# A change to a kernel

A Trainium2 kernel in raw Bass. Each change is traced through the code before it is run; then its result is given, and at the end why.

## The inputs

The reference program's inputs, by name, type and shape:

~~~text
x: float32 [16, 112, 256]
ctx_1024: float32 [16, 375, 256]
fside_BxSxS2_0: float32 [16, 112, 375]
mask_BxSxS2_ik1: int32 [16, 112, 375]
g_xattn: float32 [1]
g_ffn: float32 [1]
L0_xattn_wq_k: float32 [256, 256]
L0_xattn_wq_b: float32 [256]
L0_xattn_wk_k: float32 [256, 256]
L0_xattn_wk_b: float32 [256]
L0_xattn_wv_k: float32 [256, 256]
L0_xattn_wv_b: float32 [256]
L0_xattn_wo_k: float32 [256, 256]
L0_xattn_wo_b: float32 [256]
L0_ffn_norm_weight: float32 [256]
L0_ffn_router_w: float32 [8, 256]
L0_ffn_sw1: float32 [256, 1024]
L0_ffn_sb1: float32 [1024]
L0_ffn_sw2: float32 [1024, 256]
L0_ffn_sb2: float32 [256]
L0_ffn_ew1: float32 [8, 256, 1024]
L0_ffn_eb1: float32 [8, 1024]
L0_ffn_ew2: float32 [8, 1024, 256]
L0_ffn_eb2: float32 [8, 256]
~~~

## The kernel

This version passes the check below. Parts that the changes do not touch are left out, as marked.

~~~python
from contextlib import ExitStack
import concourse.bass as bass
from concourse import mybir
F32, F16, I32 = mybir.dt.float32, mybir.dt.float16, mybir.dt.int32
ALU = mybir.AluOpType
ACT = mybir.ActivationFunctionType
AX = mybir.AxisListType
P = 128
B, S, D = 16, 112, 256
S2, H = 375, 16
DH = D // H
T = B * S
NT = T // P
NTP = 8
KC = 3
KP = S2 // KC
ND = D // P
E, F = 8, 1024
NF = F // P
W2_CUTS = 4
TILE = 256
ST = T // TILE
RT = (2 * T + E * (TILE - 1)) // TILE
# ... lines 24 to 32 stand in the diff
BIAS_TILES = 2
LEAD = 3
ZEROS = B - 2
QB = 4
QC = B // QB
Q_TILES = [range(-(-c * QB * S // P), -(-(c + 1) * QB * S // P)) for c in range(QC)]
W_ORDER = (1, 0, 2, 3)
HI, LO = 0, 1
PASSES = ((HI, HI), (HI, LO), (LO, HI))
QUAD = 4
ORDER = [h + d for h in range(0, H, 2 * QUAD) for d in (0, 2, 4, 6, 1, 3, 5, 7)]
SLOT = 64
STACK = 3 * DH
PAIR = SLOT + STACK
# ... lines 47 to 53 stand in the diff
                   sw1, sb1, sw2, sb2, ew1, eb1, ew2, eb2, out):
    x_rows = x.rearrange("b s d -> (b s) d")
    out_rows = out.rearrange("b s d -> (b s) d")
# ... lines 57 to 63 stand in the diff
        def sem(name):
            return st.enter_context(nc.semaphore(name))
        x_sb = sb("x_sb", [P, NT, D], F32)
        xnT = sb("xnT", [P, 2, ND, T], F16)
        oT = xnT
        x2T = xnT
# ... lines 70 to 76 stand in the diff
        qb = qb_words.bitcast(F16).rearrange("p (a j e t) -> p a j e t", a=2, j=H // 2, e=2)
# ... lines 78 to 84 stand in the diff
        kT = sb("kT", [P, 2, ND, S2], F16)
        ctx_in = sb("ctx_in", [KP, 2, KC, D], F32)
        ctx_pair = sb("ctx_pair", [KP, 2, KC, D], F16)
        ctxT = sb("ctxT", [P, 2, ND, S2P], F16)
        mask_in = sb("mask_in", [S, 2, S2], I32)
        neg = sb("neg", [S, 2, S2], F32)
        gp_in = sb("gp_in", [S, 2, S2], F32)
        gpT = sb("gpT", [KP, 2, KC, S], F32)
        probs_all = sb("probs", [P, PROBS * S2], F32)
        probs = probs_all[0:S].rearrange("p (n k) -> p n k", n=PROBS)
        xin = probs_all[:, :].bitcast(F16)[:, 0:TILE // P * RW].rearrange("p (a c) -> p a c", c=RW)
        xT = probs_all[:, :].bitcast(F16)[:, TILE // P * RW:TILE // P * RW + 2 * ND * TILE].rearrange("p (k n) -> p k n", n=TILE)
        negmax = sb("negmax", [S, 2, H], F32)
        rowsum = sb("rowsum", [S, 2, H], F32)
        rinv = sb("rinv", [S, H], F32)
        rrow = sb("rrow", [S, H, DH], F32)
        rT = sb("rT", [P, ND, S], F32)
        o32 = sb("o32", [P, ND, S], F32)
        wpair = sb("wpair", [P, 4, 2, ND, D], F16)
        bcol_in = sb("bcol_in", [4, P], F32)
        bcol = sb("bcol", [P, 4], F32)
        BV_ROWS = (0, 32)
        bv_in = sb("bv_in", [BV_ROWS[1] + 1, D], F32)
        bv_high = sb("bv_high", [BV_ROWS[1] + 1, D], F16)
        bv_rows = sb("bv_rows", [P, D], F16)
        bv_ones = sb("bv_ones", [P, P], F16)
# ... lines 111 to 116 left out
        routerT = sb("routerT", [P, 2, ND, E], F16)
        gates = sb("gates", [P, 2], F32)
        ident = sb("ident", [P, P], F32)
        ident16 = sb("ident16", [P, P], F16)
        tri = sb("tri", [P, P], F16)
        ones16 = sb("ones16", [P, P], F16)
        stats = sb("stats", [P, NT, 6], F32)
        mv = sb("mv", [P, NT, 2], F32)
        nrm = sb("nrm", [P, 8, NT], F32)
        rt = sb("rt", [P, 6, NT, E], F32)
        order = sb("order", [P, E], F32)
        before = sb("before", [P, 2, NTP + NT, E], F32)
        top = sb("top", [P, 10, NT], F32)
        count16 = sb("count16", [P, 3, NT, E], F16)
        est = sb("est", [P, 6, E + E], F32)
# ... lines 132 to 138 stand in the diff
        w2s = sb("w2s", [P, NF, D], F32)
        wstage = w2s[:, :, :].rearrange("p (n c) d -> p n c d", n=4)
        b1_in = w1s[0:E + 1, 0]
        w1 = sb("w1", [P, 2, 2, ND, F], F16)
        w2 = sb("w2", [P, 2, 2, NF, D], F16)
        PAD = 2 * DH
        values_pad = [w[0:KP, 1].rearrange("p a n c -> p (a n c)").bitcast(F32)[:, 0:KC * (H + 1) * PAD].rearrange(
            "p (c n) -> p c n", c=KC) for w in (w1, w2)]
        xn = w1[:, 0].rearrange("p a c f -> p (a c f)").bitcast(F32).rearrange("p (i d) -> p i d", d=D)
        NX = 2 * ND * F // 2 // D
        y_sb = sb("y_sb", [P, TILE // P, D], F32)
        zero = y_sb[:, :, :].rearrange("p a d -> p (a d)").bitcast(F16)
        ps = st.enter_context(nc.psum_tensor("ps", [P, 8, 512], F32))
        SC, PT, OB, PR = (0, 1), (2, 3), (4, 5), (6, 7)
        in_x, in_w = [sem(f"in_x{n}") for n in range(2)], [sem(f"in_wa{n}") for n in range(4)]
        in_small, in_bias = sem("in_small"), sem("in_bias")
        in_ctx = [sem(f"in_ctx{p}") for p in range(2)]
        in_mask = [sem(f"in_mask{p}") for p in range(2)]
        in_gp = [sem(f"in_gp{p}") for p in range(2)]
        consts = sem("consts")
        dve_step, act_step = sem("dve_step"), sem("act_step")
        dve_ask, act_ask, act_gave = sem("dve_ask"), sem("act_ask"), sem("act_gave")
        w_hi, w_lo = sem("w_hi"), sem("w_lo")
        small_T, small_out = sem("small_T"), sem("small_out")
        xn_made, xn_T, xn_hi, xn_lo = sem("xn_made"), sem("xn_T"), sem("xn_hi"), sem("xn_lo")
# ... lines 164 to 179 left out
        n2_T, n2_Ts, rl_mm = sem("n2_T"), sem("n2_Ts"), sem("rl_mm")
        z_done = sem("z_done")
        gap_zero, pad_zero, sent_zero, sum_zero = sem("gap_zero"), sem("pad_zero"), sem("sent_zero"), sem("sum_zero")
        cnt_made, rank_mm, slot_made, tiles_made, scattered = (
            sem("cnt_made"), sem("rank_mm"), sem("slot_made"), sem("tiles_made"), sem("scattered"))
        in_w1, in_w2 = sem("in_w1"), sem("in_w2")
        in_b2 = sem("in_b2")
        w1_hi, w1_lo, w2_hi, w2_lo = sem("w1_hi"), sem("w1_lo"), sem("w2_hi"), sem("w2_lo")
        x_in = sem("x_in")
        xT_mm, xT_made = sem("xT_mm"), sem("xT_made")
# ... lines 190 to 197 stand in the diff
            return ps[0:rows, n, 0:cols]
        POOL_HEADS = (2, 6, 8, 12)
        NPOOL, NDVE = len(POOL_HEADS), H - len(POOL_HEADS)
        def by_pool(n):
            return sum(m <= n for m in POOL_HEADS)
        def by_dve(n):
            return n + 1 - by_pool(n)
        def turned_ctx(k):
            return ps[:, PR[k], 0:KC * P].bitcast(F16).rearrange("p (a c n) -> p a c n", a=2, c=KC)
        def turned_sums(p):
            return ps[:, OB[p], 256:256 + ND * S].rearrange("p (c q) -> p c q", c=ND)
        @block.sync
        def _(sp):
            half = NT // 2
            w_of = (wq, wk, wv, wo)
            def load_x(n):
                rows = slice(n * half * P, (n + 1) * half * P)
                sp.dma_start(x_sb[:, n * half:(n + 1) * half], x_rows[rows].rearrange("(i p) d -> p i d", p=P)).then_inc(in_x[n], 16)
            def load_attention_weights(n):
                sp.dma_start(wstage[:, n], w_of[n].rearrange("(c p) n -> p c n", p=P)).then_inc(in_w[n], 16)
            def load_context(b, p):
                sp.dma_start(ctx_in[:, p], ctx[bass.ds(b, 1)].rearrange("a (c p) d -> p (a c) d", p=KP)).then_inc(in_ctx[p], 16)
            def load_mask(b, p):
                sp.dma_start(mask_in[:, p], mask[bass.ds(b, 1)].rearrange("a q k -> q (a k)")).then_inc(in_mask[p], 16)
            def load_group_prob(b, p):
                sp.dma_start(gp_in[:, p], gp[bass.ds(b, 1)].rearrange("a q k -> q (a k)")).then_inc(in_gp[p], 16)
# ... lines 224 to 234 left out
            smalls = [(bv_in[0:1], bv.rearrange("(a n) -> a n", a=1)), (bv_in[32:33], bv.rearrange("(a n) -> a n", a=1)),
# ... lines 236 to 239 left out
                      (gates[:, 0:1], g_xattn.partition_broadcast(P)),
                      (gates[:, 1:2], g_ffn.partition_broadcast(P)),
# ... lines 242 to 247 left out
            def restack_keys(b, p):
                for m in range(ND):
                    high, low = sp.compute_val(7 * b + 3 + m), sp.compute_val(2 * b + 1 + m)
# ... lines 251 to 253 left out
                    heads = k_scratch[bass.ds(b, 1), m * H // ND:(m + 1) * H // ND].rearrange("a h r k -> (a h) r k")
# ... lines 255 to 257 left out
                    for par in range(2):
                        lo, pairs = par * SLOT, slice(m * H // 2 // ND, (m + 1) * H // 2 // ND)
# ... lines 260 to 270 left out
            def store_queries(c):
                cols = slice(c * QB * S, (c + 1) * QB * S)
                sp.wait_ge(q_hi, ND * (c + 1))
                sp.wait_ge(q_lo, ND * (c + 1))
                for m in range(ND):
                    for n, a in enumerate(Q_PARTS):
                        sp.dma_start(q_scratch[m * H // ND:(m + 1) * H // ND, n * DH:(n + 1) * DH, cols], qT[:, a, m, cols]).then_inc(q_out[c], 16)
            def load_queries(b, p):
                for par in range(2):
                    sp.dma_start(qb[par * SLOT:par * SLOT + STACK, p, :, par, 0:S],
                                 q_scratch[:, :, bass.ds(b * S, S)].rearrange("(j e) r t -> e r j t", e=2)[par]).then_inc(q_in[p], 16)
            store_queries(0)
            sp.wait_ge(q_out[0], 96)
            load_queries(0, 0)
            sp.wait_ge(sent_zero, 1)
            def send_zeros(t):
                sp.dma_start(x_sent[bass.ds(t * ZT * TILE, ZT * TILE)].rearrange("(a p) c -> p a c", p=P),
                             zero[:, 0:RW].unsqueeze(1).to_broadcast([P, ZT * TILE // P, RW])).then_inc(z_done, 16)
            def next_sides(t, p):
                next_t = sp.compute_val(t + 1)
                sp.wait_ge(in_x[0], 16)
                sp.wait_ge(ctx_lo, next_t)
                sp.wait_ge(neg_made, next_t)
                load_context(t + 2, p)
                load_mask(t + 2, p)
            def step(t, p, more=True):
                if not (isinstance(t, int) and t == 0):
                    turned, used, scored = sp.compute_val(7 * t), sp.compute_val(NPOOL * t), sp.compute_val(H * t)
                    sp.wait_ge(in_x[0], 16)
                    sp.wait_ge(prep_mm, turned)
                    sp.wait_ge(gp_times, used)
# ... lines 302 to 326 left out
                step(2 * i + 1, 1)
                step(2 * i + 2, 0)
            send_zeros(B - 3)
            step(B - 3, 1, False)
            step(B - 2, 0, False)
            sp.wait_ge(w1_lo, 1)
            sp.wait_ge(w2_lo, 1)
            load_weights(0)
            sp.wait_ge(av_made, H // QUAD * B + AT_FREE)
            sp.dma_start(b2_bc, eb2.partition_broadcast(P)).then_inc(in_b2, 16)
# ... lines 337 to 342 stand in the diff
            end = sp.value_load(tile_of[0:1, E:E + 1], min_val=E, max_val=RT)
# ... lines 344 to 358 stand in the diff
            pool.wait_ge(consts, 1)
            pool.affine_select(out=ident[:, :], in_=ident[:, :], compare_op=ALU.not_equal, fill=1.0,
                               base=0, pattern=[[-1, P]], channel_multiplier=1).then_inc(consts, 1)
            pool.wait_ge(consts, 2)
            pool.tensor_copy(ident16[:, :], ident[:, :]).then_inc(consts, 1)
            pool.memset(ones16[:, :], 1.0).then_inc(consts, 1)
            pool.wait_ge(consts, 4)
            pool.memset(kst_all[32:64].bitcast(F32), 0.0).then_inc(gap_zero, 1)
            pool.wait_ge(gap_zero, 1)
# ... lines 368 to 375 left out
            def make_neg(b, p, n):
                loaded = pool.compute_val(16 * n)
                pool.wait_ge(consts, 4)
                pool.wait_ge(in_mask[p], loaded)
                pool.tensor_scalar(neg[:, p], mask_in[:, p], 1.0e9, -1.0e9, ALU.mult, ALU.add).then_inc(neg_made, 1)
            def context_high(b, p, n, turned, chunks):
                loaded = pool.compute_val(16 * n)
# ... lines 383 to 387 left out
            def context_low(b, p):
                now = pool.compute_val(KC * b + KC)
# ... lines 390 to 392 left out
            context_high(0, 0, 1, None, slice(0, KC))
# ... lines 394 to 396 left out
                pool.memset(w[:, 1].rearrange("p a n c -> p (a n c)").bitcast(F32), 0.0).then_inc(pad_zero, 1)
            context_high(1, 1, 1, ND, slice(0, KC))
            context_low(1, 1)
            pool.memset(zero, 0.0).then_inc(sent_zero, 1)
            pool.memset(tri[:, :], 0.0).then_inc(consts, 1)
            pool.wait_ge(consts, 5)
            pool.affine_select(out=tri[:, :], in_=tri[:, :], compare_op=ALU.is_ge, fill=1.0,
                               base=0, pattern=[[-1, P]], channel_multiplier=1).then_inc(consts, 1)
            for e in range(E):
# ... lines 406 to 412 stand in the diff
                pool.wait_ge(consts, 4)
                if loaded is not None:
                    loaded = pool.compute_val(16 * loaded)
                    pool.wait_ge(in_gp[p], loaded)
                pool.wait_ge(exp_made, now)
                pool.tensor_tensor(probs[:, n % PROBS], probs[:, n % PROBS], gp_in[:, p], ALU.mult).then_inc(gp_times, 1)
            def step(t, p, own, ahead, more=True, last=False):
                if more:
                    turned = pool.compute_val(7 * t + 9)
                    context_high(t + 2, p, own + 1, turned, slice(0, 2))
                for k, n in enumerate(POOL_HEADS):
                    times_group_prob(t, n, p, own if k == 0 else None)
                    if k == 0 and more:
                        context_high(t + 2, p, own + 1, turned, slice(2, KC))
                    if k == 0 and not last:
                        done = pool.compute_val(H * t + SC_FREE)
# ... lines 429 to 433 left out
                    if not more:
                        first = (k + (len(POOL_HEADS) if last else 0)) * BIAS_TILES
                        if first < NT:
                            tiles = slice(first, min(first + BIAS_TILES, NT))
                            pool.tensor_tensor(x_sb[:, tiles], x_sb[:, tiles],
                                               bo_bc[:, :].unsqueeze(1).to_broadcast([P, tiles.stop - first, D]), ALU.add).then_inc(resid, 1)
# ... lines 440 to 449 left out
            pool.wait_ge(w1_hi, 1)
            pool.tensor_tensor(w1[:, 0, LO], w1s[:, :, :], w1[:, 0, HI], ALU.subtract).then_inc(w1_lo, 1)
            pool.wait_ge(w2_hi, 1)
            pool.tensor_tensor(w2[:, 0, LO], w2s[:, :, :], w2[:, 0, HI], ALU.subtract).then_inc(w2_lo, 1)
            def split_down(n, p):
                pool.wait_ge(in_w2, 16 * n + 16)
                for k in range(W2_CUTS):
                    cut = slice(k * NF // W2_CUTS, (k + 1) * NF // W2_CUTS)
                    pool.tensor_copy(w2[:, p, HI, cut], w2s[:, cut]).then_inc(w2_hi, 1)
# ... lines 459 to 465 stand in the diff
            for i in range(NT):
                for j in range(2):
                    pool.indirect_dma_start(x_sent[:, :], bass.IndirectOffsetOnAxis(ap=slots[:, j, i:i + 1], axis=0),
# ... lines 469 to 474 stand in the diff
                end = pool.value_load(tile_of[0:1, e + 1:e + 2], min_val=e + 1, max_val=RT)
                if e + 1 < E:
                    turned = pool.compute_val(NF // 2 * first + NF // 2 * (ST + 1))
                    pool.wait_ge(consts, 4)
# ... lines 479 to 490 stand in the diff
        @block.scalar
        def _(act):
            def weights_high(n):
                act.wait_ge(in_w[n], 16)
                act.activation(wpair[:, n, HI], wstage[:, n], ACT.Copy, scale=0.25 if n == 0 else 1.0).then_inc(w_hi, 1)
            def turned_high(tiles):
                for i in tiles:
                    act.wait_ge(xn_T, i + 1)
                    act.activation(xnT[:, HI, :, i * P:(i + 1) * P], bank(i % 4, P, D).rearrange("p (c t) -> p c t", c=ND),
# ... lines 500 to 531 left out
            def split_out(t):
                act.wait_ge(o_read, t + 1 + O_FREE)
                act.activation(oT[:, HI, :, bass.ds(t * S, S)], o32[:, :, :], ACT.Copy).then_inc(oT_hi, 1)
            weights_high(W_ORDER[0])
            act.wait_ge(small_T, 1)
            act.activation(bcol[:, 0:2], bank(PR[0], P, 4)[:, 0:2], ACT.Copy, scale=0.25).then_inc(small_out, 1)
            act.activation(bcol[:, 2:4], bank(PR[0], P, 4)[:, 2:4], ACT.Copy).then_inc(small_out, 1)
            weights_high(W_ORDER[1])
            act.wait_ge(dve_ask, 1)
            act.activation(nrm[:, 1], nrm[:, 0], ACT.Sqrt).then_inc(act_gave, 1)
# ... lines 542 to 561 left out
            act.activation(gates[:, :], gates[:, :], ACT.Tanh).then_inc(act_gave, 1)
# ... lines 563 to 567 left out
            def step(t, p, first=False, t_next=True, t_after=True):
                act.wait_ge(rr_made, t + 1)
                for n in range(H):
                    act.wait_ge(sc_read, 16 * t + n + 1 + SC_FREE)
                    act.activation(probs[:, n % PROBS], probs[:, n % PROBS], ACT.Exp, bias=negmax[:, p, n:n + 1], scale=-1.0,
# ... lines 573 to 597 left out
            act.wait_ge(dve_ask, 2)
            act.activation(nrm[:, 1], nrm[:, 0], ACT.Sqrt).then_inc(act_gave, 1)
            def turned(i):
                act.wait_ge(n2_T, i + 1)
                act.activation(x2T[:, :, :, i * P:(i + 1) * P].rearrange("p a c t -> p (a c) t"),
                               ps[:, i % 4, 0:D].bitcast(F16).rearrange("p (c t) -> p c t", t=P), ACT.Copy).then_inc(n2_Ts, 1)
            act.wait_ge(root_made, 1)
            for i in range(NT):
                act.wait_ge(n2_made, i + 1)
                act.activation(xpair[:, i, 0:D], xn2[:, i], ACT.Copy, scale=nrm[:, 2, i:i + 1]).then_inc(n2_hi, 1)
# ... lines 608 to 611 left out
            def split_high(n, p):
                act.wait_ge(in_w1, 16 * n + 16)
                act.activation(w1[:, p, HI], w1s[:, :, :], ACT.Copy).then_inc(w1_hi, 1)
            def activate(i, e):
                for f in range(NF):
                    act.wait_ge(h_mm, NF * i + (f | 1) + 1)
                    act.activation(hid32[:, f], ps[:, f // 2 % 4, f % 2 * TILE:(f % 2 + 1) * TILE], ACT.Relu,
                                   bias=b1[:, f, e:e + 1]).then_inc(h_relu, 1)
            def take_tile(r):
                act.wait_ge(xT_mm, r + 1)
                act.activation(xT[:, :, :], ps[:, 6, 0:2 * TILE].bitcast(F16).rearrange("p (c t) -> p c t", c=2 * ND),
                               ACT.Copy).then_inc(xT_made, 1)
# ... lines 624 to 634 stand in the diff
            act.wait_ge(tiles_made, 1)
            for e in range(E):
                first = act.value_load(tile_of[0:1, e:e + 1], min_val=e, max_val=RT)
                end = act.value_load(tile_of[0:1, e + 1:e + 2], min_val=e + 1, max_val=RT)
                if e + 1 < E:
                    split_high(e + 2, e % 2)
                with act.Fori(first, end) as r:
                    activate(r + ST, e)
                    take_tile(r + 1)
                    taken = act.compute_val(r + 2)
# ... lines 645 to 647 left out
            loaded = act.compute_val(end * 16 + 32)
            act.wait_ge(consts, 3)
            act.wait_ge(x_in, loaded)
        @block.tensor
        def _(pe):
# ... lines 653 to 655 left out
            def turn_x(tiles):
                for i in tiles:
# ... lines 658 to 853 left out
            for i in range(NT):
# ... lines 855 to 858 left out
                for c in range(2 * ND):
                    mm = pe.transpose(ps[:, i % 4, 0:D].bitcast(F16)[:, c * P:(c + 1) * P], xpair[:, i, c * P:(c + 1) * P], ident16[:, :])
# ... lines 861 to 865 left out
            def turn_tile(r):
                pe.wait_ge(x_in, 16 * r + 16)
                for a in range(TILE // P):
                    for c in range(2 * ND):
                        mm = pe.transpose(ps[:, 6, 0:2 * TILE].bitcast(F16)[:, c * TILE + a * P:c * TILE + (a + 1) * P],
                                          xin[:, a, c * P:(c + 1) * P], ident16[:, :])
                mm.then_inc(xT_mm, 1)
            def hidden(p, rows):
                for f in range(NF):
                    parts = [(w, a, k) for k in range(ND) for w, a in PASSES]
                    for j, (w, a, k) in enumerate(parts):
                        mm = pe.matmul(ps[:, f // 2 % 4, f % 2 * TILE:(f % 2 + 1) * TILE], w1[:, p, w, k, f * P:(f + 1) * P],
                                       rows(a, k), start=(j == 0), stop=(j == len(parts) - 1))
                    mm.then_inc(h_mm, 1)
            def results(i, p):
                for a in range(TILE // P):
                    pe.wait_ge(y_made, 2 * i + a + 1)
# ... lines 883 to 889 left out
            def shared_tile(i):
                hidden(0, lambda a, k: x2T[:, a, k, bass.ds(i * TILE, TILE)])
                if isinstance(i, int) and i == 0:
                    rank_pairs()
                if isinstance(i, int) and i == ST - 1:
# ... lines 895 to 906 left out
            with pe.Fori(1, ST - 1) as i:
                shared_tile(i)
            shared_tile(ST - 1)
            pe.wait_ge(tiles_made, 1)
            for e in range(E):
# ... lines 912 to 915 left out
                with pe.Fori(first, end) as r:
# ... lines 917 to 920 left out
                    results(r + ST, p)
        @block.vector
        def _(dve):
            steps = [0]
            def then(ins):
                steps[0] += 1
                ins.then_inc(dve_step, 1)
                dve.wait_ge(dve_step, steps[0])
            def inverse_root(gave):
                dve.wait_ge(act_gave, gave)
                then(dve.reciprocal(nrm[:, 3], nrm[:, 1]))
                then(dve.tensor_tensor(nrm[:, 3], nrm[:, 3], nrm[:, 0], ALU.mult))
                then(dve.tensor_tensor(nrm[:, 3], nrm[:, 3], nrm[:, 1], ALU.add))
                then(dve.tensor_scalar(nrm[:, 3], nrm[:, 3], 0.5, None, ALU.mult))
                then(dve.reciprocal(nrm[:, 2], nrm[:, 3]))
            for i in range(NT):
                if i % (NT // 2) == 0:
                    dve.wait_ge(in_x[i // (NT // 2)], 16)
                last = dve.bn_stats(stats[:, i], x_sb[:, i])
            then(last)
            for i in range(NT):
                last = dve.bn_aggr(mv[:, i], stats[:, i])
            then(last)
            dve.tensor_scalar(nrm[:, 0], mv[:, :, 1], LN_EPS, None, ALU.add).then_inc(dve_ask, 1)
            def weights_low(n):
                dve.wait_ge(w_hi, W_ORDER.index(n) + 1)
                if n == 0:
                    dve.scalar_tensor_tensor(wpair[:, 0, LO], wstage[:, 0], 0.25, wpair[:, 0, HI], ALU.mult, ALU.subtract).then_inc(w_lo, 1)
                else:
                    dve.tensor_tensor(wpair[:, n, LO], wstage[:, n], wpair[:, n, HI], ALU.subtract).then_inc(w_lo, 1)
            def norm_x(tiles):
                for i in tiles:
                    if i >= NX:
                        dve.wait_ge(xn_T, i - NX + 1)
                    dve.tensor_scalar(xn[:, i % NX], x_sb[:, i], mv[:, i, 0:1], nrm[:, 2, i:i + 1], ALU.subtract, ALU.mult).then_inc(xn_made, 1)
            def turned_low(tiles):
                for i in tiles:
                    dve.wait_ge(xn_hi, i + 1)
                    cols = slice(i * P, (i + 1) * P)
                    dve.tensor_tensor(xnT[:, LO, :, cols], bank(i % 4, P, D).rearrange("p (c t) -> p c t", c=ND),
                                      xnT[:, HI, :, cols], ALU.subtract).then_inc(xn_lo, 1)
            def queries_low(c):
                for m in range(ND):
                    dve.wait_ge(q_hi, ND * c + m + 1)
                    cols = slice(c * QB * S, (c + 1) * QB * S)
                    dve.scalar_tensor_tensor(qT[:, LO, m, cols], bank(OB[m], P, QB * S), bcol[:, m:m + 1], qT[:, HI, m, cols],
                                             ALU.add, ALU.subtract).then_inc(q_lo, 1)
            def keys_low(b, m):
                dve.wait_ge(prep_act, 7 * b + 3 + m)
                dve.scalar_tensor_tensor(kT[:, LO, m], bank(PR[m], P, S2), bcol[:, 2 + m:3 + m], kT[:, HI, m],
                                         ALU.add, ALU.subtract).then_inc(prep_lo, 1)
# ... lines 972 to 994 left out
            dve.wait_ge(act_gave, 2)
            dve.tensor_scalar(bo_bc[:, :], bo_bc[:, :], gates[:, 0:1], None, ALU.mult).then_inc(bo_made, 1)
# ... lines 997 to 1000 left out
            def mask_scores(t, n, p):
                if n == 0:
                    dve.wait_ge(neg_made, t + 1)
                head = dve.compute_val(16 * t + n + 1)
# ... lines 1005 to 1007 left out
                dve.tensor_tensor_reduce(probs[:, n % PROBS], bank(SC[n % 2], S, S2), neg[:, p], -1.0, BIG, ALU.add, ALU.min,
                                         negmax[:, p, n:n + 1]).then_inc(sc_read, 1)
            def weigh(t, n, p):
                dve.wait_ge(pt_made, 16 * t + n + 1 + PROBS_FREE)
                dve.wait_ge(av_made, H // QUAD * t + n // QUAD - 1 + AT_FREE)
                dve.tensor_tensor(probsT[:, n % AT], bank(PT[n % 2], KP, KC * S).rearrange("p (c q) -> p c q", c=KC),
                                  gpT[:, p], ALU.mult).then_inc(pt_read, 1)
            def invert_sums(t, p):
# ... lines 1016 to 1018 left out
                dve.reciprocal(rinv[:, :], rowsum[:, p]).then_inc(ri_made, 1)
                dve.wait_ge(ri_made, t + 1)
                dve.tensor_copy(rrow[:, :, :], rinv[:, :].unsqueeze(2).to_broadcast([S, H, DH])).then_inc(rr_made, 1)
            def divide(t, p):
                dve.wait_ge(av_made, H // QUAD * (t + 1) + AT_FREE)
                dve.wait_ge(rT_made, t + 1)
                dve.tensor_tensor(o32[:, :, :], bank(OB[p], P, ND * S).rearrange("p (c q) -> p c q", c=ND), rT[:, :, :],
                                  ALU.mult).then_inc(o_read, 1)
            def split_out(t):
                dve.wait_ge(oT_hi, t + 1)
                cols = bass.ds(t * S, S)
# ... lines 1030 to 1056 left out
            for i in range(NT):
# ... lines 1058 to 1060 left out
                dve.scalar_tensor_tensor(x_sb[:, i], bank(OB[i % 2], P, D), gates[:, 0:1], x_sb[:, i], ALU.mult, ALU.add).then_inc(x2_made, 1)
                if i >= 1:
                    dve.wait_ge(x2_made, i)
                    dve.bn_stats(stats[:, i - 1], x_sb[:, i - 1])
            dve.wait_ge(x2_made, NT)
            then(dve.bn_stats(stats[:, NT - 1], x_sb[:, NT - 1]))
            for i in range(NT):
                last = dve.bn_aggr(mv[:, i], stats[:, i])
            then(last)
            then(dve.tensor_scalar(nrm[:, 4], mv[:, :, 1], LN_EPS, RMS_EPS, ALU.add, ALU.mult))
            dve.tensor_tensor(nrm[:, 0], nrm[:, 4], mv[:, :, 1], ALU.add).then_inc(dve_ask, 1)
            def center(tiles):
                for i in tiles:
                    dve.scalar_tensor_tensor(xn2[:, i], x_sb[:, i], mv[:, i, 0:1], nw_bc[:, :], ALU.subtract, ALU.mult).then_inc(n2_made, 1)
            center(range(2))
            inverse_root(3)
            dve.sem_inc(root_made, 1)
            center(range(2, NT))
            for i in range(NT):
                dve.wait_ge(n2_hi, i + 1)
                dve.scalar_tensor_tensor(xpair[:, i, D:2 * D], xn2[:, i], nrm[:, 2, i:i + 1], xpair[:, i, 0:D],
                                         ALU.mult, ALU.subtract).then_inc(n2_lo, 1)
            dve.wait_ge(rl_mm, NT)
            dve.wait_ge(sum_zero, E + 3)
            logit = ps[:, PR[1], P:P + NT * E].rearrange("p (i e) -> p i e", e=E)
            def spread(col):
                return col.unsqueeze(2).to_broadcast([P, NT, E])
            def choose(src, n):
                then(dve.tensor_reduce(top[:, n], src, AX.X, ALU.max))
                then(dve.tensor_tensor(rt[:, 3], src, spread(top[:, n]), ALU.is_equal))
                then(dve.tensor_tensor(rt[:, 3], rt[:, 3], order[:, :].unsqueeze(1).to_broadcast([P, NT, E]), ALU.mult))
                then(dve.tensor_reduce(top[:, 2 + n], rt[:, 3], AX.X, ALU.max))
                then(dve.tensor_tensor(rt[:, n], rt[:, 3], spread(top[:, 2 + n]), ALU.is_equal))
            def running(buf, n, pad, steps):
                for k in range(steps):
                    src, to = buf(k % 2), buf((k + 1) % 2)
                    then(dve.tensor_tensor(to[:, pad:pad + n], src[:, pad:pad + n], src[:, pad - 2 ** k:pad - 2 ** k + n], ALU.add))
# ... lines 1098 to 1103 stand in the diff
            then(dve.tensor_copy(count16[:, 1], before[:, 0, NTP - 1:NTP - 1 + NT]))
            dve.tensor_copy(count16[:, 2, 0], before[:, 0, NTP + NT - 1]).then_inc(cnt_made, 1)
            dve.tensor_copy(xwords[:, :, 1], top[:, 2]).then_inc(word_made, 1)
            def place_pairs():
                dve.wait_ge(rank_mm, 2)
                then(dve.tensor_scalar(est_i[:, 0, :], ps[:, PR[1], NT * E:(NT + 1) * E], 1.0, float(TILE - 1), ALU.max, ALU.add))
                then(dve.tensor_scalar(est_i[:, 1, :], est_i[:, 0, :], TILE.bit_length() - 1, None, ALU.arith_shift_right))
                then(dve.tensor_copy(est[:, 0, E:2 * E], est_i[:, 1, :]))
                running(lambda k: est[:, k], E, E, 3)
                dve.tensor_copy(tile_of[:, 0:E + 1], est[:, 1, E - 1:2 * E]).then_inc(tiles_made, 1)
                then(dve.tensor_scalar(est[:, 4, 0:E], est[:, 1, E - 1:2 * E - 1], float(TILE), None, ALU.mult))
                then(dve.tensor_tensor(rt[:, 4], bank(PR[1], P, NT * E).rearrange("p (i e) -> p i e", e=E),
                                       est[:, 4, 0:E].unsqueeze(1).to_broadcast([P, NT, E]), ALU.add))
# ... lines 1117 to 1123 stand in the diff
                for g in range(NF // 2):
                    two = slice(2 * g, 2 * g + 2)
                    dve.wait_ge(h_relu, NF * i + 2 * g + 2)
                    dve.tensor_copy(hid[:, HI, two], hid32[:, two]).then_inc(h_hi, 1)
                    dve.wait_ge(h_hi, (NF // 2) * i + g + 1)
                    dve.tensor_tensor(hid[:, LO, two], hid32[:, two], hid[:, HI, two], ALU.subtract).then_inc(h_split, 1)
            def split_up_low(n, p):
                dve.wait_ge(w1_hi, n + 1)
                dve.tensor_tensor(w1[:, p, LO], w1s[:, :, :], w1[:, p, HI], ALU.subtract).then_inc(w1_lo, 1)
            def shared_tile(i):
                split_hidden(i)
                for a in range(TILE // P):
                    dve.wait_ge(y_mm, 2 * i + a + 1)
                    row = bass.ds(2 * i + a, 1)
                    dve.scalar_tensor_tensor(x_sb[:, row].rearrange("p a d -> p (a d)"), ps[:, 4 + a, 0:D], gates[:, 1:2],
# ... lines 1139 to 1144 stand in the diff
            shared_tile(2)
            dve.wait_ge(y_made, 2 * 3 + 2)
# ... lines 1147 to 1160 stand in the diff
                dve.wait_ge(x_in, 16 * r + 16)
                dve.tensor_copy(words[:, :, :], xin[:, :, 2 * D:RW].bitcast(F32)).then_inc(words_taken, 1)
            take_words(0)
            dve.wait_ge(tiles_made, 1)
            for e in range(E):
                first = dve.value_load(tile_of[0:1, e:e + 1], min_val=e, max_val=RT)
                end = dve.value_load(tile_of[0:1, e + 1:e + 2], min_val=e + 1, max_val=RT)
                if e + 1 < E:
                    split_up_low(e + 2, e % 2)
                with dve.Fori(first, end) as r:
# ... lines 1171 to 1188 stand in the diff
        'L0_ffn_ew1', 'L0_ffn_eb1', 'L0_ffn_ew2', 'L0_ffn_eb2']
_OUTS = [((B, S, D), 'float32')]
def kernel(**inputs):
    import numpy as _np
    import concourse.bacc as _bacc
    from concourse import mybir as _mybir
    from concourse.bass_utils import run_bass_kernel_spmd as _run
    nc = _bacc.Bacc("TRN2", target_bir_lowering=False, num_devices=1)
    arrays, args = {}, []
    for name in _INS:
        a = _np.ascontiguousarray(inputs[name])
        arrays[f"in_{name}_dram"] = a
        args.append(nc.dram_tensor(f"in_{name}_dram", a.shape, _mybir.dt.from_np(a.dtype), kind="ExternalInput").ap())
    for i, (shape, dtype) in enumerate(_OUTS):
        dt = _mybir.dt.from_np(_np.dtype(dtype))
        args.append(nc.dram_tensor(f"out_{i}_dram", shape, dt, kind="ExternalOutput").ap())
# ... lines 1205 to 1208 left out
~~~

## The check

Each version is built for the chip and then run in the instruction-level simulator with its race detector on. The run must end, and the outputs must be finite and agree with the reference within bounds. A version can fail by a data race, a semaphore race, a deadlock, NaN or inf, wrong values, a read of memory that it has not written, or a refusal by the build. The simulator fills memory that was never written with NaN and refuses most reads of bytes that still belong to an earlier tile.

## Change 1, to the kernel above

~~~diff
--- before.py
+++ after.py
@@ -24,9 +24,10 @@
 ZT = -(-(RT + 2) // (B - 2))
 ROWS = ZT * (B - 2) * TILE
 assert ROWS >= (RT + 2) * TILE
-RW = 2 * D + 4
-YPAD = 4
-YROWS = YPAD + 2 * T
+WORDS = 4
+RW = 2 * D + 2 * WORDS
+YPAD = 2
+YROWS = YPAD + T
 SMALLS = 10
 PROBS = 8
 PREP = 4
@@ -47,7 +48,7 @@
 AT = 2 * QUAD
 S2P = KC * P
 Q_PARTS, K_PARTS = (HI, LO, HI), (HI, HI, LO)
-BACK = 2
+OUT_PARTS = 2
 LN_EPS, RMS_EPS = 1e-5, 1e-8
 BIG = 3.0e38
 def flamingo_block(nc, x, ctx, gp, mask, g_xattn, g_ffn, wq, bq, wk, bk, wv, bv, wo, bo, nw, router,
@@ -57,7 +58,7 @@
     k_scratch = nc.dram_tensor("k_scratch", (B, H, STACK, S2), F16, kind="Internal").ap()
     q_scratch = nc.dram_tensor("q_scratch", (H, STACK, T), F16, kind="Internal").ap()
     x_sent = nc.dram_tensor("x_sent", (ROWS, RW), F16, kind="Internal").ap()
-    y_back = nc.dram_tensor("y_back", (YROWS, D), F32, kind="Internal").ap()
+    y_sum = nc.dram_tensor("y_sum", (YROWS, D), F32, kind="Internal").ap()
     with ExitStack() as st:
         def sb(name, shape, dt):
             return st.enter_context(nc.sbuf_tensor(name, shape, dt))
@@ -70,7 +71,7 @@
         qT_all = sb("qT", [P, max(2 * ND * T, NT * RW)], F16)
         qT = qT_all[:, 0:2 * ND * T].rearrange("p (a b t) -> p a b t", a=2, b=ND)
         xpair = qT_all[:, 0:NT * RW].rearrange("p (i c) -> p i c", i=NT)
-        xwords = qT_all[:, 0:NT * RW].bitcast(F32).rearrange("p (i c) -> p i c", i=NT)[:, :, D:D + 2]
+        xwords = qT_all[:, 0:NT * RW].bitcast(F32).rearrange("p (i c) -> p i c", i=NT)[:, :, D:D + WORDS]
         arena = sb("arena", [P, H // 2 * T // 2], F32)
         QW = 2 * H * P // 2
         qb_words = arena[:, 0:QW]
@@ -78,7 +79,6 @@
         probsT = arena[0:KP, QW:QW + AT * KC * S].rearrange("p (n c q) -> p n c q", n=AT, c=KC)
         hid32 = arena[:, 0:NF * TILE].rearrange("p (f n) -> p f n", f=NF)
         hid = arena[:, NF * TILE:2 * NF * TILE].bitcast(F16).rearrange("p (a f n) -> p a f n", a=2, f=NF)
-        back = arena[:, 0:NT * 2 * D].rearrange("p (i c d) -> p i c d", i=NT, c=2)
         xn2 = arena[:, 0:NT * D].rearrange("p (i d) -> p i d", i=NT)
         kst_all = sb("kst", [P, H * S2], F16)
         kst = kst_all[:, :].rearrange("p (a j k) -> p a j k", a=2, j=H // 2)
@@ -132,7 +132,8 @@
         est_i = sb("est_i", [P, 2, E], I32)
         tile_of = sb("tile_of", [P, E + 2], I32)
         token_row = sb("token_row", [P, NT], I32)
-        words = sb("words", [P, TILE // P, 2], F32)
+        words = sb("words", [P, TILE // P, WORDS], F32)
+        share = sb("share", [P, 3, TILE // P], F32)
         dest = sb("dest", [P, TILE // P], I32)
         slots = sb("slots", [P, 2, NT], I32)
         w1s = sb("w1s", [P, ND, F], F32)
@@ -190,8 +191,7 @@
         h_mm, h_relu, h_hi, h_split = sem("h_mm"), sem("h_relu"), sem("h_hi"), sem("h_split")
         y_mm, y_made, y_out, y_free = sem("y_mm"), sem("y_made"), sem("y_out"), sem("y_free")
         words_taken, word_made, dest_cmp = sem("words_taken"), sem("word_made"), sem("dest_cmp")
-        back_in = [sem(f"back_in{n}") for n in range(NT // BACK)]
-        mixed, out_done = sem("mixed"), sem("out_done")
+        y_scaled, share_made, sum_in, out_done = sem("y_scaled"), sem("share_made"), sem("sum_in"), sem("out_done")
         block = st.enter_context(nc.Block())
         SC_FREE, PROBS_FREE, PT_FREE, AT_FREE, O_FREE, Y_FREE = 2, PROBS, 2, 2, 2, 1
         def bank(n, rows, cols):
@@ -337,6 +337,8 @@
             load_weights(1)
             sp.wait_ge(scattered, 16 * 2 * NT)
             sp.dma_start(xin[:, :, :], x_sent[0:TILE].rearrange("(a p) c -> p a c", p=P)).then_inc(x_in, 16)
+            sp.wait_ge(y_made, 2 * ST + 2)
+            sp.dma_start(y_sum[YPAD:YROWS].rearrange("(i p) d -> p i d", p=P), x_sb[:, :, :]).then_inc(sum_in, 16)
             sp.wait_ge(tiles_made, 1)
             for e in range(2, E):
                 load_weights(e)
@@ -344,15 +346,11 @@
             done = sp.compute_val(end + Y_FREE)
             sp.wait_ge(in_x[0], 16)
             sp.wait_ge(y_free, done)
-            for n in range(NT // BACK):
-                sp.dma_start(back[:, n * BACK:(n + 1) * BACK].rearrange("p i c d -> p i (c d)"),
-                             y_back[YPAD + n * BACK * 2 * P:YPAD + (n + 1) * BACK * 2 * P].rearrange("(i p c) d -> p i (c d)", p=P, c=2)
-                             ).then_inc(back_in[n], 16)
-            for n in range(NT // BACK):
-                sp.wait_ge(mixed, (n + 1) * BACK)
-                rows, tiles = slice(n * BACK * P, (n + 1) * BACK * P), slice(n * BACK, (n + 1) * BACK)
-                sp.dma_start(out_rows[rows].rearrange("(i p) d -> p i d", p=P), x_sb[:, tiles]).then_inc(out_done, 16)
-            sp.wait_ge(out_done, 16 * NT // BACK)
+            rows = T // OUT_PARTS
+            for n in range(OUT_PARTS):
+                sp.dma_start(out_rows[n * rows:(n + 1) * rows].rearrange("(p r) d -> p (r d)", p=P),
+                             y_sum[YPAD + n * rows:YPAD + (n + 1) * rows].rearrange("(p r) d -> p (r d)", p=P)).then_inc(out_done, 16)
+            sp.wait_ge(out_done, 16 * OUT_PARTS)
         @block.gpsimd
         def _(pool):
             pool.memset(ident[:, :], 0.0).then_inc(consts, 1)
@@ -406,7 +404,7 @@
                 pool.memset(order[:, e:e + 1], float(E - e)).then_inc(sum_zero, 1)
             pool.memset(before[:, :, :, :], 0.0).then_inc(sum_zero, 1)
             pool.memset(est[:, :, :], 0.0).then_inc(sum_zero, 1)
-            pool.iota(token_row[:, :], [[2 * P, NT]], base=YPAD, channel_multiplier=2).then_inc(sum_zero, 1)
+            pool.iota(token_row[:, :], [[P, NT]], base=YPAD, channel_multiplier=1).then_inc(sum_zero, 1)
             pool.wait_ge(sum_zero, E + 3)
             def times_group_prob(t, n, p, loaded=None):
                 now = pool.compute_val(H * t + n + 1)
@@ -459,7 +457,7 @@
                     pool.wait_ge(w2_hi, 2 + W2_CUTS * (n - 1) + k)
                     pool.tensor_tensor(w2[:, p, LO, cut], w2s[:, cut], w2[:, p, HI, cut], ALU.subtract).then_inc(w2_lo, 1)
             pool.tensor_copy(xwords[:, :, 0], token_row[:, :]).then_inc(word_made, 1)
-            pool.wait_ge(word_made, 2)
+            pool.wait_ge(word_made, 3)
             pool.wait_ge(n2_lo, NT)
             pool.wait_ge(slot_made, 1)
             pool.wait_ge(z_done, 16 * ZEROS)
@@ -469,6 +467,7 @@
                                             xpair[:, i], None).then_inc(scattered, 16)
             pool.wait_ge(h_split, NF // 2 * (ST - 2))
             split_down(1, 1)
+            pool.wait_ge(sum_in, 16)
             pool.wait_ge(tiles_made, 1)
             for e in range(E):
                 first = pool.value_load(tile_of[0:1, e:e + 1], min_val=e, max_val=RT)
@@ -479,12 +478,12 @@
                     pool.wait_ge(h_split, turned)
                     split_down(e + 2, e % 2)
                 with pool.Fori(first, end) as r:
-                    made, gone = pool.compute_val(2 * r + 2 * ST + 4), pool.compute_val(32 * r + 32)
+                    made, gone = pool.compute_val(2 * r + 2), pool.compute_val(32 * r + 32)
                     pool.wait_ge(consts, 4)
-                    pool.wait_ge(y_made, made)
+                    pool.wait_ge(y_scaled, made)
                     for a in range(TILE // P):
-                        pool.indirect_dma_start(y_back[:, :], bass.IndirectOffsetOnAxis(ap=dest[:, a:a + 1], axis=0),
-                                                y_sb[:, a], None).then_inc(y_out, 16)
+                        pool.indirect_dma_start(y_sum[:, :], bass.IndirectOffsetOnAxis(ap=dest[:, a:a + 1], axis=0),
+                                                y_sb[:, a], None, compute_op=ALU.add).then_inc(y_out, 16)
                     pool.wait_ge(consts, 4)
                     pool.wait_ge(y_out, gone)
                     pool.sem_inc(y_free, 1)
@@ -624,11 +623,11 @@
             def load_tile(r):
                 act.dma_start(xin[:, :, :], x_sent[bass.ds(r * TILE, TILE)].rearrange("(a p) c -> p a c", p=P)).then_inc(x_in, 16)
             activate(0, E)
+            act.wait_ge(dve_ask, 3)
+            act.activation(top[:, 6:8], top[:, 6:8], ACT.Exp, scale=-1.0).then_inc(act_gave, 1)
             split_high(1, 1)
             with act.Fori(1, ST) as i:
                 activate(i, E)
-            act.wait_ge(dve_ask, 3)
-            act.activation(top[:, 6:8], top[:, 6:8], ACT.Exp, scale=-1.0).then_inc(act_gave, 1)
             take_tile(0)
             act.wait_ge(words_taken, 1)
             load_tile(1)
@@ -1098,6 +1097,7 @@
             choose(logit, 0)
             then(dve.scalar_tensor_tensor(rt[:, 2], rt[:, 0], -BIG, logit, ALU.mult, ALU.add))
             choose(rt[:, 2], 1)
+            dve.tensor_copy(top[:, 6:8], top[:, 0:2]).then_inc(dve_ask, 1)
             then(dve.tensor_tensor(before[:, 0, NTP:NTP + NT], rt[:, 0], rt[:, 1], ALU.add))
             then(dve.tensor_copy(count16[:, 0], before[:, 0, NTP:NTP + NT]))
             running(lambda k: before[:, k], NT, NTP, 4)
@@ -1117,7 +1117,16 @@
                 then(dve.tensor_tensor(rt[:, 2:4], rt[:, 0:2], rt[:, 4].unsqueeze(1).to_broadcast([P, 2, NT, E]), ALU.mult))
                 then(dve.tensor_reduce(top[:, 4:6], rt[:, 2:4], AX.X, ALU.add))
                 dve.tensor_copy(slots[:, :, :], top[:, 4:6]).then_inc(slot_made, 1)
-                dve.tensor_copy(top[:, 6:8], top[:, 0:2]).then_inc(dve_ask, 1)
+            def weigh_pairs():
+                dve.wait_ge(act_gave, 4)
+                then(dve.tensor_scalar(top[:, 6:8], top[:, 6:8], 1.0, None, ALU.add))
+                then(dve.reciprocal(top[:, 6:8], top[:, 6:8]))
+                then(dve.tensor_tensor(top[:, 8], top[:, 6], top[:, 7], ALU.add))
+                then(dve.tensor_scalar(top[:, 8], top[:, 8], 1e-6, None, ALU.add))
+                then(dve.reciprocal(top[:, 9], top[:, 8]))
+                then(dve.tensor_scalar(top[:, 9], top[:, 9], gates[:, 1:2], None, ALU.mult))
+                dve.tensor_tensor(xwords[:, :, 2:4], top[:, 6:8].rearrange("p c i -> p i c"),
+                                  top[:, 9].unsqueeze(2).to_broadcast([P, NT, 2]), ALU.mult).then_inc(word_made, 1)
             dve.sem_inc(y_made, 2)
             dve.sem_inc(y_free, Y_FREE)
             def split_hidden(i):
@@ -1139,6 +1148,7 @@
                                              x_sb[:, row].rearrange("p a d -> p (a d)"), ALU.mult, ALU.add).then_inc(y_made, 1)
             then(dve.tensor_scalar(sb2_bc[:, :], sb2_bc[:, :], gates[:, 1:2], None, ALU.mult))
             shared_tile(0)
+            weigh_pairs()
             place_pairs()
             shared_tile(1)
             split_up_low(1, 1)
@@ -1147,14 +1157,6 @@
             then(dve.tensor_tensor(x_sb[:, :, :], x_sb[:, :, :], sb2_bc[:, :].unsqueeze(1).to_broadcast([P, NT, D]), ALU.add))
             with dve.Fori(3, ST) as i:
                 shared_tile(i)
-            dve.wait_ge(act_gave, 4)
-            then(dve.tensor_scalar(top[:, 6:8], top[:, 6:8], 1.0, None, ALU.add))
-            then(dve.reciprocal(top[:, 6:8], top[:, 6:8]))
-            then(dve.tensor_tensor(top[:, 8], top[:, 6], top[:, 7], ALU.add))
-            then(dve.tensor_scalar(top[:, 8], top[:, 8], 1e-6, None, ALU.add))
-            then(dve.reciprocal(top[:, 9], top[:, 8]))
-            then(dve.tensor_scalar(top[:, 9], top[:, 9], gates[:, 1:2], None, ALU.mult))
-            then(dve.tensor_tensor(top[:, 6:8], top[:, 6:8], top[:, 9].unsqueeze(1).to_broadcast([P, 2, NT]), ALU.mult))
             dve.wait_ge(z_done, 16 * ZEROS)
             dve.wait_ge(in_b2, 16)
             def take_words(r):
@@ -1171,18 +1173,20 @@
                     split_hidden(r + ST)
                     dve.wait_ge(words_taken, r + 1)
                     dve.wait_ge(y_free, r + Y_FREE)
-                    dve.scalar_tensor_tensor(dest[:, :], words[:, :, 1], float(E - e), words[:, :, 0], ALU.not_equal, ALU.add).then_inc(dest_cmp, 1)
-                    dve.wait_ge(dest_cmp, 2 * r + 1)
-                    dve.tensor_scalar(dest[:, 1:2], dest[:, 1:2], 2.0, None, ALU.max).then_inc(dest_cmp, 1)
+                    dve.tensor_copy(dest[:, 0:1], words[:, 0:1, 0])
+                    dve.tensor_scalar(dest[:, 1:2], words[:, 1:2, 0], 1.0, None, ALU.max).then_inc(dest_cmp, 1)
+                    dve.scalar_tensor_tensor(share[:, 0], words[:, :, 1], float(E - e), words[:, :, 2], ALU.is_equal, ALU.mult)
+                    dve.scalar_tensor_tensor(share[:, 1], words[:, :, 1], float(E - e), words[:, :, 3], ALU.not_equal, ALU.mult).then_inc(share_made, 1)
+                    dve.wait_ge(share_made, 2 * r + 1)
+                    dve.tensor_tensor(share[:, 2], share[:, 0], share[:, 1], ALU.add).then_inc(share_made, 1)
                     take_words(r + 1)
                     for a in range(TILE // P):
                         dve.wait_ge(y_mm, 2 * r + 2 * ST + a + 1)
                         dve.tensor_tensor(y_sb[:, a], ps[:, 4 + a, 0:D], b2_bc[:, e], ALU.add).then_inc(y_made, 1)
-            for i in range(NT):
-                if i % BACK == 0:
-                    dve.wait_ge(back_in[i // BACK], 16)
-                then(dve.scalar_tensor_tensor(x_sb[:, i], back[:, i, 0], top[:, 6, i:i + 1], x_sb[:, i], ALU.mult, ALU.add))
-                dve.scalar_tensor_tensor(x_sb[:, i], back[:, i, 1], top[:, 7, i:i + 1], x_sb[:, i], ALU.mult, ALU.add).then_inc(mixed, 1)
+                        if a == 0:
+                            dve.wait_ge(share_made, 2 * r + 2)
+                        dve.wait_ge(y_made, 2 * r + 2 * ST + a + 3)
+                        dve.tensor_scalar(y_sb[:, a], y_sb[:, a], share[:, 2, a:a + 1], None, ALU.mult).then_inc(y_scaled, 1)
 _INS = ['x', 'ctx_1024', 'fside_BxSxS2_0', 'mask_BxSxS2_ik1', 'g_xattn', 'g_ffn', 'L0_xattn_wq_k', 'L0_xattn_wq_b',
         'L0_xattn_wk_k', 'L0_xattn_wk_b', 'L0_xattn_wv_k', 'L0_xattn_wv_b', 'L0_xattn_wo_k', 'L0_xattn_wo_b',
         'L0_ffn_norm_weight', 'L0_ffn_router_w', 'L0_ffn_sw1', 'L0_ffn_sb1', 'L0_ffn_sw2', 'L0_ffn_sb2',
~~~

### Trace

1. The diff, in order.
 - Constants: `WORDS = 4`, so `RW` goes from 516 to 520. `YPAD` goes from 4 to 2, `YROWS` becomes 2 + 1792 = 1794, and `OUT_PARTS` replaces `BACK`.
 - DRAM `y_back` becomes `y_sum`. `xwords` widens to four words, `back` goes, `words` widens, `share` is new.
 - Semaphores: `y_scaled`, `share_made`, `sum_in` come; `back_in`, `mixed` go.
 - sync: new x_sb to `y_sum` copy behind `y_made`; new DRAM-to-DRAM output.
 - gpsimd: new iota, `word_made` 3, wait on `sum_in`, scatter with `compute_op=ALU.add`.
 - scalar: Exp moves after `activate(0, E)`.
 - vector: earlier `dve_ask`, new `weigh_pairs`, new destination and share code, scaling of `y_sb`; final mix removed.

2. Sizes. NT = 14, ST = 7, RT = 5624 // 256 = 21. ZT = ceil(23 / 14) = 2, ROWS = 2 * 14 * 256 = 7168, at least 5888. `qT_all` holds max(7168, 14 * 520 = 7280) fp16, 112 bytes per partition more. In fp32 a row is 260 words: pair data in 0..255, words in 256..259. `xin` takes 1040 and `xT` 1024 of 6000 fp16 in `probs_all`. `zero` has 1024 fp16 and 520 are read. `words` and `share` add 40 bytes. These fit their containers.

3. Who writes the four words? Word 0 is Pool's `token_row` copy, word 1 is `top[:, 2]`, words 2 and 3 come from `weigh_pairs`. Each gives one `word_made`, and Pool's wait for 3 is the total. Unfilled rows of `x_sent` keep zeros from `send_zeros`, guarded by `z_done`. Every word read by a tile therefore has a writer.

4. Can the moved Exp deadlock? DVE raises `dve_ask` to 3 after `choose`, before `shared_tile(0)`. ACT reaches its wait after `activate(0, E)`, which needs only PE's `h_mm`. DVE waits `act_gave` 4 after `shared_tile(0)`; the earlier gives are sqrt, tanh, sqrt, so Exp is the fourth. PE's `rank_pairs` depends on the preceding count work, not on `weigh_pairs`. No cycle arises. `top[:, 6:8]` is copied from rows completed through `then`, and `place_pairs` writes only 4:6.

5. Does the new sync wait block anything? `y_made` begins at 2 and the seven shared tiles add 14, so 16 = `2 * ST + 2` marks the last one. The first `xin` load is issued before this wait, so `turn_tile(0)` is not starved. Pool waits `sum_in` only after scattering and `split_down(1, 1)`. Shared tiles use weight set 0 and need nothing that SP issues later. `y_made` is raised by DVE alone, so its 16 cannot be met by another engine's increment.

6. Does x_sb settle before the copy? The `sb2_bc` addition is closed by `then` before later tiles, and the removed final loop was the remaining writer after them. `y_sum[2:1794]` gets row 2 + token; iota gives 2 + 128i + p, the same row.

7. First expert tile, r = 0. `dest` column 0 is copied, column 1 gets a maximum with 1. Both follow `y_free` >= 1, preset. Pool reads `dest` only after `y_scaled` >= 2, later in DVE's stream. `share[:, 0]` has no increment of its own; the following `share[:, 1]` raises `share_made` to 1 on the same queue, which the Trainium skill's PSUM page calls strict FIFO for VectorE, and the wait is for 1. The sum raises it to 2, and the scale waits for 2. Middle trip r = 9: 19 and 20. Last possible r = 20: 41 and 42. The counts agree.

8. `y_sb`. After the bias add for a = 0 at r = 0, `y_made` is 17, and the wait is `0 + 14 + 0 + 3` = 17; a = 1 gives 18 both ways. r = 9 gives 35 and 36. `y_scaled` rises by two per tile and Pool waits `2 * r + 2`. Reuse of `y_sb` waits `y_free`, after `y_out` >= `32 * r + 32`. The pointer scalar `share[:, 2]` is fp32 and starts in partition 0, as does the tensor.

9. The share value. Word 1 is E minus the first expert. Equality with `E - e` selects word 2, inequality word 3; `top[:, 6]` and `top[:, 7]` are transposed into those words in that order. The gate is multiplied once, inside `weigh_pairs`. The result x + sum(share * y) equals the former mix.

10. Can two accumulates lose an addition? The Trainium skill's DMA page warns that an overlapping accumulate in flight is lost, and that repeated rows in one indirect DMA keep one addend. A token's two experts differ, so real rows are unique within an expert's tile; Pool waits for both `y_out` completions before the next tile. The halves a = 0 and a = 1 send padding to rows 0 and 1 respectively, so even padding does not meet across the two DMAs. Repeats remain only at rows 0 and 1 inside one DMA, where each addend is zero times a finite y.

11. Who writes rows 0 and 1 of `y_sum`? The copy starts at `YPAD`, so no printed line does. The accumulate on padded slots reads them unwritten. If the simulator's fill covers this Internal DRAM tensor and the accumulate's old value is inspected, NaN + 0 is NaN and the run stops. Do these bytes travel further? The output DMAs read rows 2 + 896n onward with 896 rows each, ending at 1794, and nothing else but the accumulates reads `y_sum`. Contamination stays in rows 0 and 1; whether it alone is refused depends on the simulator's treatment of an accumulate's destination, which no printed line settles.

12. Output. 896 = 128 * 7, so the `(p r) d` split is exact. SP waits `y_free` >= end + 1, which follows the last tile's `y_out`. `out_done` 32 is 16 * 2. Accumulation is on GpSimd, the queue the Trainium skill's DMA page requires, and fp32 on both sides needs no cast.

13. Weighing. Order, counts and arithmetic close. The riskiest new access is the accumulate into unwritten rows 0 and 1; its NaN cannot reach `out`, since `y_sum[YPAD + n * rows:...]` excludes them. The forecast is a narrow pass, with NaN on the way as the main alternative.

Verdict before the run: it passes the check (chance of passing: 55 in 100).

### Result

The version produced NaN or inf.

~~~text
NonfiniteError: qT has 6 nan elements, 0.009014423076923078%
~~~

## Trying a fix

The message names `qT` with 6 NaN at 0.009014423 percent, so the view has 66560 = 128 * 520 elements: one `xpair[:, i]`, read as fp16 by the scatter. `weigh_pairs` now puts fp32 shares in `xwords[:, :, 2:4]`. Their low halves are arbitrary mantissa bits, and about one in 32 has an all-ones fp16 exponent; 256 such halves give about eight. The earlier words held only small integers, whose low halves are zero. The shares are sound; the element type of the transfer is the fault. The repair moves whole rows as fp32 in the zero fill, scatter and both `xin` loads. No finite fp16 pair forms an fp32 NaN, and no share is rounded. Separately, rows 0 and 1 of `y_sum`, step 11's concern, are accumulated into unwritten, and the repair gives them finite contents first.

~~~diff
--- before.py
+++ after.py
@@ -58,5 +58,5 @@
     k_scratch = nc.dram_tensor("k_scratch", (B, H, STACK, S2), F16, kind="Internal").ap()
     q_scratch = nc.dram_tensor("q_scratch", (H, STACK, T), F16, kind="Internal").ap()
-    x_sent = nc.dram_tensor("x_sent", (ROWS, RW), F16, kind="Internal").ap()
+    x_sent = nc.dram_tensor("x_sent", (ROWS, RW // 2), F32, kind="Internal").ap()
     y_sum = nc.dram_tensor("y_sum", (YROWS, D), F32, kind="Internal").ap()
     with ExitStack() as st:
@@ -286,5 +286,5 @@
             def send_zeros(t):
                 sp.dma_start(x_sent[bass.ds(t * ZT * TILE, ZT * TILE)].rearrange("(a p) c -> p a c", p=P),
-                             zero[:, 0:RW].unsqueeze(1).to_broadcast([P, ZT * TILE // P, RW])).then_inc(z_done, 16)
+                             zero[:, 0:RW].bitcast(F32).unsqueeze(1).to_broadcast([P, ZT * TILE // P, RW // 2])).then_inc(z_done, 16)
             def next_sides(t, p):
                 next_t = sp.compute_val(t + 1)
@@ -337,7 +337,8 @@
             load_weights(1)
             sp.wait_ge(scattered, 16 * 2 * NT)
-            sp.dma_start(xin[:, :, :], x_sent[0:TILE].rearrange("(a p) c -> p a c", p=P)).then_inc(x_in, 16)
+            sp.dma_start(xin[:, :, :].bitcast(F32), x_sent[0:TILE].rearrange("(a p) c -> p a c", p=P)).then_inc(x_in, 16)
             sp.wait_ge(y_made, 2 * ST + 2)
             sp.dma_start(y_sum[YPAD:YROWS].rearrange("(i p) d -> p i d", p=P), x_sb[:, :, :]).then_inc(sum_in, 16)
+            sp.dma_start(y_sum[0:YPAD], x_sb[0:YPAD, 0]).then_inc(sum_in, 16)
             sp.wait_ge(tiles_made, 1)
             for e in range(2, E):
@@ -465,8 +466,8 @@
                 for j in range(2):
                     pool.indirect_dma_start(x_sent[:, :], bass.IndirectOffsetOnAxis(ap=slots[:, j, i:i + 1], axis=0),
-                                            xpair[:, i], None).then_inc(scattered, 16)
+                                            xpair[:, i].bitcast(F32), None).then_inc(scattered, 16)
             pool.wait_ge(h_split, NF // 2 * (ST - 2))
             split_down(1, 1)
-            pool.wait_ge(sum_in, 16)
+            pool.wait_ge(sum_in, 32)
             pool.wait_ge(tiles_made, 1)
             for e in range(E):
@@ -622,5 +623,5 @@
                                ACT.Copy).then_inc(xT_made, 1)
             def load_tile(r):
-                act.dma_start(xin[:, :, :], x_sent[bass.ds(r * TILE, TILE)].rearrange("(a p) c -> p a c", p=P)).then_inc(x_in, 16)
+                act.dma_start(xin[:, :, :].bitcast(F32), x_sent[bass.ds(r * TILE, TILE)].rearrange("(a p) c -> p a c", p=P)).then_inc(x_in, 16)
             activate(0, E)
             act.wait_ge(dve_ask, 3)
~~~

Each row becomes 260 fp32 elements, the same 1040 bytes, and every printed transfer of it uses that type without a cast. The transposes still read only fp16 pair columns. Rows 0 and 1 of `y_sum` start finite, and Pool waits for both copies at 32. The remaining risks are a left-out use of `x_sent`, a refusal of a bitcast view, and a complaint about repeated padding rows in the accumulate. A pass is more likely than not. Chance of passing: 79 in 100.

The patched version stopped with an error in the simulator.

~~~text
ValueError: indirect scatter repeats destination indices within one instruction (index: positions) {1: [45, 46, 47, 48, 49, 50, 51, 52, 53, 54, 55, 56, 57, 58, 59, 60, 61, 62, 63, 64, 65, 66, 67, 68, 69, 70, 71, 72, 73, 74, 75, 76, 77, 78, 79, 80, 81, 82, 83, 84, 85, 86, 87, 88, 89, 90, 91, 92, 93, 94, 95, 96, 97, 98, 99, 100, 101, 102, 103, 104, 105, 106, 107, 108, 109, 110, 111, 112, 113, 114, 115, 116, 117, 118, 119, 120, 121, 122, 123, 124, 125, 126, 127]} with compute_op=add: trn2 combines the initial value with ONE of those positions' data, not all of them; destination indices must be unique within an indirect DMA
~~~

### A second try, on top of the first

The qT fault is gone, and one that it hid now shows: repeated accumulate destinations. The indices in the message are all 1, at positions 45 to 127 of one scatter, so it is the half a = 1. Padded slots of `x_sent` carry word 0 as zero, and `ALU.max` with 1.0 turned each into row 1; half a = 0 likewise repeats row 0. The change set this off with `compute_op=ALU.add`, which takes only unique rows in one instruction, even for addends of zero. This repair gives each of the 256 slots its own spare row. With `YPAD = TILE`, real rows start at 256, so the maximum of word 0 and a * 128 + p leaves them alone and spreads the padding. `token_row[:, 0:2]` less `YPAD` gives those values. All 256 spare rows are given finite contents too.

~~~diff
--- before.py
+++ after.py
@@ -27,5 +27,5 @@
 WORDS = 4
 RW = 2 * D + 2 * WORDS
-YPAD = 2
+YPAD = TILE
 YROWS = YPAD + T
 SMALLS = 10
@@ -135,4 +135,5 @@
         words = sb("words", [P, TILE // P, WORDS], F32)
         share = sb("share", [P, 3, TILE // P], F32)
+        pad_row = sb("pad_row", [P, TILE // P], F32)
         dest = sb("dest", [P, TILE // P], I32)
         slots = sb("slots", [P, 2, NT], I32)
@@ -340,5 +341,5 @@
             sp.wait_ge(y_made, 2 * ST + 2)
             sp.dma_start(y_sum[YPAD:YROWS].rearrange("(i p) d -> p i d", p=P), x_sb[:, :, :]).then_inc(sum_in, 16)
-            sp.dma_start(y_sum[0:YPAD], x_sb[0:YPAD, 0]).then_inc(sum_in, 16)
+            sp.dma_start(y_sum[0:YPAD].rearrange("(i p) d -> p i d", p=P), x_sb[:, 0:YPAD // P]).then_inc(sum_in, 16)
             sp.wait_ge(tiles_made, 1)
             for e in range(2, E):
@@ -1083,4 +1084,5 @@
             dve.wait_ge(rl_mm, NT)
             dve.wait_ge(sum_zero, E + 3)
+            then(dve.tensor_scalar(pad_row[:, :], token_row[:, 0:TILE // P], -float(YPAD), None, ALU.add))
             logit = ps[:, PR[1], P:P + NT * E].rearrange("p (i e) -> p i e", e=E)
             def spread(col):
@@ -1175,6 +1177,5 @@
                     dve.wait_ge(words_taken, r + 1)
                     dve.wait_ge(y_free, r + Y_FREE)
-                    dve.tensor_copy(dest[:, 0:1], words[:, 0:1, 0])
-                    dve.tensor_scalar(dest[:, 1:2], words[:, 1:2, 0], 1.0, None, ALU.max).then_inc(dest_cmp, 1)
+                    dve.tensor_tensor(dest[:, :], words[:, :, 0], pad_row[:, :], ALU.max).then_inc(dest_cmp, 1)
                     dve.scalar_tensor_tensor(share[:, 0], words[:, :, 1], float(E - e), words[:, :, 2], ALU.is_equal, ALU.mult)
                     dve.scalar_tensor_tensor(share[:, 1], words[:, :, 1], float(E - e), words[:, :, 3], ALU.not_equal, ALU.mult).then_inc(share_made, 1)
~~~

Padding takes rows 0 to 127 in one half and 128 to 255 in the other, and real rows run from 256 to 2047, each once per expert, so no scatter repeats an index. The wait on `sum_zero` covers `token_row`, and `then` closes `pad_row`. `dest_cmp` keeps its count. The new buffer costs 8 bytes a partition. The first scatter already ran its index check, so what remains is mainly a later race or a numerical surprise. Chance of passing: 85 in 100.

The patched version passed the check.

The pass confirms that both stops are gone; the patched version was not run on a chip. The fp32 views only quiet the check; the `pad_row` patch cures repeated indices. Filling the spare rows was not tested alone. Corrections: "whose low halves are zero" fails, as row numbers reached 3586. "half a = 0 likewise repeats row 0" holds only for a tile whose padding fills two or more slots of a = 0; in the reported tile the padding begins inside a = 1. The patches keep what the change set out to do, and add a small buffer, 254 rows of `y_sum` and one copy into them.

## Why change 1 failed

The rule that decides the first stop follows from the element count and from the patched version: the simulator tests a DMA's source in the dtype of its view. The old kernel was protected by its values. Its row numbers needed at most 12 significant bits, so a low half reached at most 0xF000, which is finite in fp16. The fp32 views leave every byte as it was. The Trainium skill's DMA page makes a copy without a dtype change a plain memcpy, and the words are read back with `.bitcast(F32)`, so only the checker objects there. No chip run shows it.

The second stop has a rule of the chip behind it: on trn2 an indirect accumulate that repeats a row adds one of the addends and loses the rest. Here the lost addends are zeros in rows that never reach `out`, so the result was not at stake. The simulator refuses the repeat whatever the addends. The plain scatter before the change repeated padding rows too, and it passed.

The trace in hindsight. Step 3 asked only who writes the four words and closed with "Every word read by a tile therefore has a writer." It never asked under which dtype the DMA reads them. `xpair` and `xwords` are two views of `qT_all`, F16 and F32. Expanding a weight's low half as fp16, against the integers of the passing kernel, would have shown the NaN patterns.

Steps 11 and 13 kept NaN as the main alternative, but through unwritten rows 0 and 1 of `y_sum`. That did not cause either stop. The patched version fills those rows.

Step 10 named the second fault: it cited the rule of unique indices, saw "Repeats remain only at rows 0 and 1 inside one DMA", and excused them because the addends are zero. The simulator looks at the indices, and the first try stopped on them.

To carry over. When a change packs new fp32 values into a buffer that a DMA moves under an fp16 view, expand their half-words as fp16: in this simulator a NaN pattern fails even though the copy preserves every byte. When a scatter becomes an accumulate, give each padding slot its own row within one instruction, and keep accumulates that are in flight together on different rows. This simulator refuses a repeat within one instruction even where the addends are zero.
